# Order of the FFN layernorm, its hi/lo split and the router on VectorE, in the steady loop and in the last group

A Trainium2 kernel in raw Bass, reviewed for correctness before it was run.

## The reference

~~~python
import numpy as np
import jax
import jax.numpy as jnp
def _softmax(x, axis=-1):
    return jax.nn.softmax(x, axis=axis)
def _gelu(x):
    return jax.nn.gelu(x, approximate=True)
def _silu(x):
    return jax.nn.silu(x)
def _sigmoid(x):
    return jax.nn.sigmoid(x)
def _layernorm(x, axis=-1, eps=1e-05):
    m = jnp.mean(x, axis=axis, keepdims=True)
    v = jnp.var(x, axis=axis, keepdims=True)
    return (x - m) / jnp.sqrt(v + eps)
def _scatter_add(tgt, idx, src, axis=0):
    return tgt.at[idx].add(src)
def _segment_sum(src, seg, n):
    return jax.ops.segment_sum(src, seg, n)
kernel_name = 'mk_conv_attn_hybrid_d2_conv_nchw256_r4_436eb7'
def setup_inputs(seed: int=0):
    np.random.seed(seed)
    _w = jnp.asarray
    def _rec_inputs():
        import jax
        import jax.numpy as jnp
        _gk = jax.random.key(seed)
        x = -0.0003929 + 0.9999 * jax.random.normal(jax.random.fold_in(_gk, 1), (16, 64, 16, 16), jnp.float32)
        return x
    x = _rec_inputs()
    def _L0_conv_setup():
        import jax, jax.numpy as jnp
        import numpy as np
        B, D, LP, P = (16, 64, 16, 16)
        N = 64
        F = LP * P
        HID = 128
        NODE_SLICES = {'A': (0, 32), 'B': (32, 48), 'C': (48, 64)}
        EDGE_TYPES = [('A', 'B'), ('B', 'A'), ('A', 'C'), ('C', 'A'), ('B', 'C'), ('C', 'B'), ('A', 'A'), ('B', 'B'), ('C', 'C')]
        E = len(EDGE_TYPES)
        ks = jax.random.split(jax.random.key(seed), 8)
        s = lambda fan: 1.0 / np.sqrt(fan)
        return {'x': jax.random.normal(ks[0], (B, D, LP, P), jnp.float32), 'W1': jax.random.normal(ks[1], (D, N), jnp.float32) * s(D), 'b1': jnp.zeros((N,), jnp.float32), 'Wl': jax.random.normal(ks[2], (E, F, HID), jnp.float32) * s(F), 'bl': jnp.zeros((E, HID), jnp.float32), 'Wr': jax.random.normal(ks[3], (E, F, HID), jnp.float32) * s(F), 'Wf': jax.random.normal(ks[4], (HID, F), jnp.float32) * s(HID), 'bf': jnp.zeros((F,), jnp.float32), 'W2': jax.random.normal(ks[5], (N, D), jnp.float32) * s(N), 'b2': jnp.zeros((D,), jnp.float32), 'period': P}
    _L0_conv_all = _L0_conv_setup()
    _L0_conv_in = {k: v for k, v in _L0_conv_all.items() if k in ('W1', 'b1', 'Wl', 'bl', 'Wr', 'Wf', 'bf', 'W2', 'b2')}
    del _L0_conv_all
    def _L1_attn_setup():
        import jax, jax.numpy as jnp
        import numpy as np
        B, T, D = (4, 1024, 64)
        EXPAND, D_STATE = (2, 16)
        INNER = D * EXPAND
        key = jax.random.key(seed)
        ks = jax.random.split(key, 8)
        s = 0.02
        return {'x': jax.random.normal(ks[0], (B, T, D), jnp.float32), 'W_in': jax.random.normal(ks[1], (D, 2 * INNER), jnp.float32) * s, 'b_in': jnp.zeros((2 * INNER,), jnp.float32), 'W_conv': jax.random.normal(ks[2], (INNER, INNER), jnp.float32) * s, 'b_conv': jnp.zeros((INNER,), jnp.float32), 'A_log': jax.random.normal(ks[3], (INNER, D_STATE), jnp.float32) * 0.01, 'W_bc': jax.random.normal(ks[4], (INNER, 2 * D_STATE), jnp.float32) * s, 'b_bc': jnp.zeros((2 * D_STATE,), jnp.float32), 'W_dt': jax.random.normal(ks[5], (INNER, INNER), jnp.float32) * s, 'b_dt': jnp.zeros((INNER,), jnp.float32), 'W_out': jax.random.normal(ks[6], (INNER, D), jnp.float32) * s, 'b_out': jnp.zeros((D,), jnp.float32)}
    _L1_attn_all = _L1_attn_setup()
    _L1_attn_in = {k: v for k, v in _L1_attn_all.items() if k in ('W_in', 'b_in', 'W_conv', 'b_conv', 'A_log', 'W_bc', 'b_bc', 'W_dt', 'b_dt', 'W_out', 'b_out')}
    del _L1_attn_all
    def _L1_ffn_setup():
        import jax, jax.numpy as jnp
        import numpy as np
        TOP_K = 2
        LN_EPS = 1e-05
        key = jax.random.key(seed)
        ks = jax.random.split(key, 8)
        B, S, D, E, H = (16, 256, 64, 8, 256)
        x = jax.random.normal(ks[0], (B, S, D), dtype=jnp.float32)
        Wr = jax.random.normal(ks[1], (D, E), dtype=jnp.float32) * 0.1
        br = jnp.zeros((E,), dtype=jnp.float32)
        ln_g = jnp.ones((E, D), dtype=jnp.float32)
        ln_b = jnp.zeros((E, D), dtype=jnp.float32)
        W1 = jax.random.normal(ks[2], (E, D, H), dtype=jnp.float32) * (1.0 / np.sqrt(D))
        b1 = jnp.zeros((E, H), dtype=jnp.float32)
        W2 = jax.random.normal(ks[3], (E, H, D), dtype=jnp.float32) * (1.0 / np.sqrt(H))
        b2 = jnp.zeros((E, D), dtype=jnp.float32)
        return {'x': x, 'Wr': Wr, 'br': br, 'ln_g': ln_g, 'ln_b': ln_b, 'W1': W1, 'b1': b1, 'W2': W2, 'b2': b2}
    _L1_ffn_all = _L1_ffn_setup()
    _L1_ffn_in = {k: v for k, v in _L1_ffn_all.items() if k in ('Wr', 'br', 'ln_g', 'ln_b', 'W1', 'b1', 'W2', 'b2')}
    del _L1_ffn_all
    return {'x': x, 'L0_conv_W1': _L0_conv_in['W1'], 'L0_conv_b1': _L0_conv_in['b1'], 'L0_conv_Wl': _L0_conv_in['Wl'], 'L0_conv_bl': _L0_conv_in['bl'], 'L0_conv_Wr': _L0_conv_in['Wr'], 'L0_conv_Wf': _L0_conv_in['Wf'], 'L0_conv_bf': _L0_conv_in['bf'], 'L0_conv_W2': _L0_conv_in['W2'], 'L0_conv_b2': _L0_conv_in['b2'], 'L1_attn_W_in': _L1_attn_in['W_in'], 'L1_attn_b_in': _L1_attn_in['b_in'], 'L1_attn_W_conv': _L1_attn_in['W_conv'], 'L1_attn_b_conv': _L1_attn_in['b_conv'], 'L1_attn_A_log': _L1_attn_in['A_log'], 'L1_attn_W_bc': _L1_attn_in['W_bc'], 'L1_attn_b_bc': _L1_attn_in['b_bc'], 'L1_attn_W_dt': _L1_attn_in['W_dt'], 'L1_attn_b_dt': _L1_attn_in['b_dt'], 'L1_attn_W_out': _L1_attn_in['W_out'], 'L1_attn_b_out': _L1_attn_in['b_out'], 'L1_ffn_Wr': _L1_ffn_in['Wr'], 'L1_ffn_br': _L1_ffn_in['br'], 'L1_ffn_ln_g': _L1_ffn_in['ln_g'], 'L1_ffn_ln_b': _L1_ffn_in['ln_b'], 'L1_ffn_W1': _L1_ffn_in['W1'], 'L1_ffn_b1': _L1_ffn_in['b1'], 'L1_ffn_W2': _L1_ffn_in['W2'], 'L1_ffn_b2': _L1_ffn_in['b2']}
def reference(x, L0_conv_W1, L0_conv_b1, L0_conv_Wl, L0_conv_bl, L0_conv_Wr, L0_conv_Wf, L0_conv_bf, L0_conv_W2, L0_conv_b2, L1_attn_W_in, L1_attn_b_in, L1_attn_W_conv, L1_attn_b_conv, L1_attn_A_log, L1_attn_W_bc, L1_attn_b_bc, L1_attn_W_dt, L1_attn_b_dt, L1_attn_W_out, L1_attn_b_out, L1_ffn_Wr, L1_ffn_br, L1_ffn_ln_g, L1_ffn_ln_b, L1_ffn_W1, L1_ffn_b1, L1_ffn_W2, L1_ffn_b2):
    import jax
    import jax.numpy as jnp
    def _L0_conv_ref(x, W1, b1, Wl, bl, Wr, Wf, bf, W2, b2, period):
        import jax, jax.numpy as jnp
        import numpy as np
        B, D, LP, P = (16, 64, 16, 16)
        N = 64
        F = LP * P
        HID = 128
        NODE_SLICES = {'A': (0, 32), 'B': (32, 48), 'C': (48, 64)}
        EDGE_TYPES = [('A', 'B'), ('B', 'A'), ('A', 'C'), ('C', 'A'), ('B', 'C'), ('C', 'B'), ('A', 'A'), ('B', 'B'), ('C', 'C')]
        E = len(EDGE_TYPES)
        b = x.shape[0]
        h = jnp.einsum('bdlp,dn->bnlp', x, W1) + b1[None, :, None, None]
        hf = h.reshape(b, N, -1)
        xt = {t: hf[:, lo:hi] for t, (lo, hi) in NODE_SLICES.items()}
        mu = {t: v.mean(axis=1) for t, v in xt.items()}
        contribs = {t: [] for t in NODE_SLICES}
        for i, (s_t, d_t) in enumerate(EDGE_TYPES):
            c = (mu[s_t] @ Wl[i] + bl[i])[:, None, :] + jnp.einsum('bnf,fh->bnh', xt[d_t], Wr[i])
            contribs[d_t].append(c)
        outs = []
        for t in ('A', 'B', 'C'):
            o = jnp.mean(jnp.stack(contribs[t]), axis=0)
            o = jax.nn.relu(o) @ Wf + bf
            outs.append(o)
        out = jnp.concatenate(outs, axis=1)
        out = out.reshape(b, N, -1, period)
        y = jnp.einsum('bnlp,nd->bdlp', out, W2) + b2[None, :, None, None]
        return y
    def _L1_attn_ref(x, W_in, b_in, W_conv, b_conv, A_log, W_bc, b_bc, W_dt, b_dt, W_out, b_out):
        import jax, jax.numpy as jnp
        import numpy as np
        B, T, D = (4, 1024, 64)
        EXPAND, D_STATE = (2, 16)
        INNER = D * EXPAND
        x_proj = x @ W_in + b_in
        x_main, x_gate = jnp.split(x_proj, 2, axis=-1)
        x_conv = jax.nn.silu(x_main @ W_conv + b_conv)
        A = -jnp.exp(A_log)
        x_bc = x_conv @ W_bc + b_bc
        B_proj, C_proj = jnp.split(x_bc, 2, axis=-1)
        dt = jax.nn.softplus(x_conv @ W_dt + b_dt)
        def scan_step(h, inputs):
            x_t, dt_t, B_t, C_t = inputs
            A_bar = jnp.exp(dt_t[..., None] * A)
            B_bar = dt_t[..., None] * B_t[:, None, :]
            h_new = A_bar * h + B_bar * x_t[..., None]
            y_t = (h_new * C_t[:, None, :]).sum(axis=-1)
            return (h_new, y_t)
        tm = lambda a: jnp.swapaxes(a, 0, 1)
        h0 = jnp.zeros((x.shape[0], INNER, D_STATE), x_conv.dtype)
        _, y_seq = jax.lax.scan(scan_step, h0, (tm(x_conv), tm(dt), tm(B_proj), tm(C_proj)))
        y = jnp.swapaxes(y_seq, 0, 1)
        y = y * jax.nn.silu(x_gate)
        return y @ W_out + b_out
    def _L1_ffn_ref(x, Wr, br, ln_g, ln_b, W1, b1, W2, b2):
        import jax, jax.numpy as jnp
        import numpy as np
        TOP_K = 2
        LN_EPS = 1e-05
        B, S, D = x.shape
        N = B * S
        xt = x.reshape(N, D)
        logits = xt @ Wr + br
        probs = jax.nn.softmax(logits, axis=-1)
        top_p, top_idx = jax.lax.top_k(probs, TOP_K)
        weights = top_p / top_p.sum(axis=-1, keepdims=True)
        mu = xt.mean(axis=-1, keepdims=True)
        var = ((xt - mu) ** 2).mean(axis=-1, keepdims=True)
        xn = (xt - mu) * jax.lax.rsqrt(var + LN_EPS)
        xe = xn[None, :, :] * ln_g[:, None, :] + ln_b[:, None, :]
        h = jax.nn.gelu(jnp.einsum('end,edh->enh', xe, W1) + b1[:, None, :], approximate=False)
        y = jnp.einsum('enh,ehd->end', h, W2) + b2[:, None, :]
        y_tok = jnp.transpose(y, (1, 0, 2))
        sel = jnp.take_along_axis(y_tok, top_idx[:, :, None], axis=1)
        out = (weights[:, :, None] * sel).sum(axis=1)
        return out.reshape(B, S, D)
    def _gn(v, G=32, eps=1e-05):
        B_, C_, H_, W_ = v.shape
        g = v.reshape(B_, G, C_ // G, H_, W_)
        m = jnp.mean(g, axis=(2, 3, 4), keepdims=True)
        s = jnp.var(g, axis=(2, 3, 4), keepdims=True)
        return ((g - m) / jnp.sqrt(s + eps)).reshape(v.shape)
    def _ln_c(v, eps=1e-06):
        m = jnp.mean(v, axis=1, keepdims=True)
        s = jnp.var(v, axis=1, keepdims=True)
        return (v - m) / jnp.sqrt(s + eps)
    def _ln_t(v, eps=1e-05):
        m = jnp.mean(v, axis=-1, keepdims=True)
        s = jnp.var(v, axis=-1, keepdims=True)
        return (v - m) / jnp.sqrt(s + eps)
    def _to_tokens(v):
        B_, C_, H_, W_ = v.shape
        return v.reshape(B_, C_, H_ * W_).transpose(0, 2, 1)
    def _from_tokens(t, like):
        B_, C_, H_, W_ = like.shape
        return t.transpose(0, 2, 1).reshape(B_, C_, H_, W_)
    x = x + _L0_conv_ref(_gn(x), L0_conv_W1, L0_conv_b1, L0_conv_Wl, L0_conv_bl, L0_conv_Wr, L0_conv_Wf, L0_conv_bf, L0_conv_W2, L0_conv_b2, 16)
    t = _to_tokens(x)
    t = t + _L1_attn_ref(_ln_t(t), L1_attn_W_in, L1_attn_b_in, L1_attn_W_conv, L1_attn_b_conv, L1_attn_A_log, L1_attn_W_bc, L1_attn_b_bc, L1_attn_W_dt, L1_attn_b_dt, L1_attn_W_out, L1_attn_b_out)
    t = t + _L1_ffn_ref(_ln_t(t), L1_ffn_Wr, L1_ffn_br, L1_ffn_ln_g, L1_ffn_ln_b, L1_ffn_W1, L1_ffn_b1, L1_ffn_W2, L1_ffn_b2)
    x = _from_tokens(t, x)
    return x
_drawn_inputs = setup_inputs
def setup_inputs(seed=0):
    import zlib
    import numpy as np
    out = dict(_drawn_inputs(seed))
    spreads = {'L0_conv_b1': (0.0, 0.1),
     'L0_conv_bl': (0.0, 0.1),
     'L0_conv_bf': (0.0, 0.1),
     'L0_conv_b2': (0.0, 0.1),
     'L1_attn_b_in': (0.0, 0.8),
     'L1_attn_b_conv': (0.0, 0.8),
     'L1_attn_b_bc': (0.0, 0.8),
     'L1_attn_b_dt': (0.0, 0.8),
     'L1_attn_b_out': (0.0, 2.0),
     'L1_ffn_br': (0.0, 2.0),
     'L1_ffn_ln_g': (1.0, 0.6),
     'L1_ffn_ln_b': (0.0, 0.8),
     'L1_ffn_b1': (0.0, 2.0),
     'L1_ffn_b2': (0.0, 2.0)}
    factors = {'L1_attn_W_in': 8.0,
     'L1_attn_W_conv': 8.0,
     'L1_attn_A_log': 8.0,
     'L1_attn_W_bc': 8.0,
     'L1_attn_W_dt': 8.0,
     'L1_attn_W_out': 8.0,
     'L1_ffn_Wr': 8.0,
     'L1_ffn_W1': 8.0,
     'L1_ffn_W2': 8.0}
    for name, (base, spread) in spreads.items():
        noise = np.random.default_rng([zlib.crc32(name.encode()), seed]).standard_normal(out[name].shape)
        drawn = base * np.exp(spread * noise) if base else spread * noise
        out[name] = jnp.asarray(drawn.astype(out[name].dtype))
    for name, factor in factors.items():
        out[name] = (out[name] * factor).astype(out[name].dtype)
    return out
~~~

## The kernel before

This version passed the check below.

Parts that the change does not touch are left out, as marked.

~~~python
import concourse.bass as bass
from concourse import mybir
from contextlib import ExitStack
B, D, HW = 16, 64, 256
HALF = B // 2
G = HALF
T = 2 * HW
HID, NODES, NE = 128, 64, 9
NODE = {"A": (0, 32), "B": (32, 48), "C": (48, 64)}
EDGES = [("A", "B"), ("B", "A"), ("A", "C"), ("C", "A"), ("B", "C"), ("C", "B"), ("A", "A"), ("B", "B"), ("C", "C")]
INNER, ST = 128, 16
BLK = INNER // ST
NBLK = INNER // BLK
SLOTS = NBLK // 2
CHUNKS = 4
EXP, FH = 8, 256
KC = FH // 128
NROWS = EXP * KC + NE + 2 + 1 + 1 + 1 + EXP + 1 + EXP + EXP
EPS = 1e-5
R, _at = {}, 0
for _name, _n in (("b1", EXP * KC), ("bl", NE), ("b_in", 2), ("b_conv", 1), ("b_dt", 1),
                  ("b_out", 1), ("b2", EXP), ("cb2", 1), ("ln_g", EXP), ("ln_b", EXP)):
# ... lines 23 to 25 left out
SEMS = """ld_x0 ld_x1 ld_rows ld_wgn ld_wr ld_wl ld_wf ld_wssm ld_ffn ld_dup
# ... lines 27 to 39 left out
def build(nc, x, cW1, cb1, Wl, bl, Wr, Wf, bf, cW2, cb2, W_in, b_in, W_conv, b_conv, A_log, W_bc, b_bc,
          W_dt, b_dt, W_out, b_out, fWr, fbr, ln_g, ln_b, W1, b1, W2, b2, out):
    fp32, f32r = mybir.dt.float32, mybir.dt.float32r
    ALU = mybir.AluOpType
    ACT = mybir.ActivationFunctionType
    AX = mybir.AxisListType.X
    dt_dram = nc.dram_tensor("dt_scratch", (2, BLK, NBLK, T), fp32, kind="Internal").ap()
    u_dram = nc.dram_tensor("u_scratch", (2, BLK, NBLK, T), fp32, kind="Internal").ap()
    ctx = ExitStack()
    with ctx:
        def sb(name, shape, dt=fp32):
            return ctx.enter_context(nc.sbuf_tensor(name, shape, dt))
        S = {n: ctx.enter_context(nc.semaphore(n)) for n in SEMS}
# ... lines 53 to 118 left out
        RING = 6
# ... lines 120 to 164 left out
        P = ctx.enter_context(nc.psum_tensor("P", [128, 8, 512], fp32))
        BB = 2
        XD, XA, XB, XC, YS = 3, 4, 5, 6, 7
# ... lines 168 to 551 left out
        def dve_t1(eng, g, p):
            eng.wait_ge(S["po"], g + 1)
            v.scalar_tensor_tensor(out=t1[:, p, :], in0=P[:, XC, 0:HW], scalar=cols[:, R["b_out"]:R["b_out"] + 1],
                                   in1=res[:, slice(g * HW, g * HW + HW)], op0=ALU.add, op1=ALU.add).then_inc(S["t1"], 1)
        def dve_lnF(eng, g):
            eng.wait_ge(S["rs2"], g + 1)
            since(eng, "lg", 2 * g)
            v.tensor_tensor(tns[:, :], P[:, XB, 0:HW], rs2[:, :], ALU.mult).then_inc(S["tn"], 1)
        def dve_xn2(eng, g):
            eng.wait_ge(S["rq"], g + 1)
            since(eng, "xl2", g)
            for h in range(2):
                q = slice(64 * h, 64 * h + 64)
                v.tensor_tensor(xnt2[:, HW * h:HW * h + HW], P[q, XB, 0:HW], rqs[q, :], ALU.mult).then_inc(S["xn2"], 1)
            eng.wait_ge(S["xn2"], 2 * (g + 1))
            since(eng, "f1", EXP * KC * g)
            v.tensor_copy(X2[0:64, :], xnt2[:, :]).then_inc(S["xh2"], 1)
            eng.wait_ge(S["xh2"], g + 1)
            v.tensor_tensor(X2[64:128, :], xnt2[:, :], X2[0:64, :], ALU.subtract).then_inc(S["xl2"], 1)
        def dve_router1(eng, g):
            eng.wait_ge(S["lg"], 2 * (g + 1))
            since(eng, "dd", g)
            v.tensor_tensor(rt[:, 0], P[:, XB, HW:HW + 4 * EXP].rearrange("p (c e) -> p c e", e=EXP),
                            rep(brs[:, :], 1, 4), ALU.add).then_inc(S["lgb"], 1)
            eng.wait_ge(S["lgb"], g + 1)
            v.tensor_reduce(rv[:, 0], rt[:, 0], AX, ALU.max).then_inc(S["m1"], 1)
            eng.wait_ge(S["m1"], g + 1)
            since(eng, "ex", g)
            v.tensor_tensor(rt[:, 1], rt[:, 0], rep(rv[:, 0], 2, EXP), ALU.subtract).then_inc(S["dd"], 1)
        def dve_router2(eng, g):
            bc = lambda k: rep(rv[:, k], 2, EXP)
            eng.wait_ge(S["ex"], g + 1)
            v.scalar_tensor_tensor(out=rt[:, 3], in0=rt[:, 2], scalar=1.0, in1=rank[:, :, :], op0=ALU.is_ge, op1=ALU.mult).then_inc(S["s1"], 1)
            eng.wait_ge(S["s1"], g + 1)
            v.tensor_reduce(rv[:, 1], rt[:, 3], AX, ALU.max).then_inc(S["ms1"], 1)
            eng.wait_ge(S["ms1"], g + 1)
            v.tensor_tensor(rt[:, 4], rt[:, 3], bc(1), ALU.is_equal).then_inc(S["o1"], 1)
            eng.wait_ge(S["o1"], g + 1)
            v.scalar_tensor_tensor(out=rt[:, 5], in0=rt[:, 4], scalar=-2.0, in1=rt[:, 2], op0=ALU.mult, op1=ALU.add).then_inc(S["e2"], 1)
            eng.wait_ge(S["e2"], g + 1)
            v.tensor_reduce(rv[:, 2], rt[:, 5], AX, ALU.max).then_inc(S["m2"], 1)
            eng.wait_ge(S["m2"], g + 1)
            v.tensor_tensor(rt[:, 6], rt[:, 5], bc(2), ALU.is_equal).then_inc(S["s2"], 1)
            v.tensor_scalar(rv[:, 4], rv[:, 2], 1.0, None, ALU.add).then_inc(S["den"], 1)
            eng.wait_ge(S["s2"], g + 1)
            v.tensor_tensor(rt[:, 7], rt[:, 6], rank[:, :, :], ALU.mult).then_inc(S["s2r"], 1)
            eng.wait_ge(S["den"], g + 1)
            v.reciprocal(rv[:, 5], rv[:, 4]).then_inc(S["rden"], 1)
            eng.wait_ge(S["s2r"], g + 1)
            v.tensor_reduce(rv[:, 3], rt[:, 7], AX, ALU.max).then_inc(S["ms2"], 1)
            eng.wait_ge(S["ms2"], g + 1)
            v.tensor_tensor(rt[:, 8], rt[:, 7], bc(3), ALU.is_equal).then_inc(S["o2"], 1)
            eng.wait_ge(S["o2"], g + 1)
            v.tensor_tensor(rt[:, 9], rt[:, 8], bc(2), ALU.mult).then_inc(S["num"], 1)
            eng.wait_ge(S["num"], g + 1)
            v.tensor_tensor(rt[:, 10], rt[:, 9], rt[:, 4], ALU.add).then_inc(S["wt"], 1)
            eng.wait_ge(S["wt"], g + 1)
            eng.wait_ge(S["rden"], g + 1)
            v.tensor_tensor(rt[:, 11], rt[:, 10], bc(5), ALU.mult).then_inc(S["vhi"], 1)
            eng.wait_ge(S["vhi"], 2 * g + 1)
            w4 = rt[:, 11].rearrange("p (q h) e -> p q h e", h=2)
            since(eng, "wtr", 2 * g)
            v.tensor_copy(vv[:, :, :, 0, :].bitcast(f32r), w4).then_inc(S["vhi"], 1)
            eng.wait_ge(S["vhi"], 2 * g + 2)
            v.tensor_tensor(vv[:, :, :, 1, :], w4, vv[:, :, :, 0, :], ALU.subtract).then_inc(S["vlo"], 1)
        def dve_expert(eng, g, e):
            if e % 2 == 0:
                eng.wait_ge(S["f2"], EXP * KC * g + 2 * KC * (e // 2 + 1))
                eng.wait_ge(S["wb"], EXP // 2 * g + e // 2 + 1)
            since(eng, "acc", EXP * g + max(e - 3, 0))
            v.scalar_tensor_tensor(out=mes[:, e % 4, :], in0=P[:, (XC, XD)[e // 2 % 2], HW * (e % 2):HW * (e % 2) + HW],
                                   scalar=cols[:, R["b2"] + e:R["b2"] + e + 1], in1=wbs[:, e, :],
                                   op0=ALU.add, op1=ALU.mult).then_inc(S["me"], 1)
        @block.vector
        def _(eng):
            rv3 = res[:, :].rearrange("p (b f) -> p b f", b=HALF)
            for b in range(HALF):
                if b % (HALF // 2) == 0:
                    eng.wait_ge(S["ld_x%d" % (b // (HALF // 2))], 32)
                v.bn_stats(stats[:, b, :], rv3[:, b, :]).then_inc(S["gn_stat"], 1)
            eng.wait_ge(S["gn_stat"], HALF)
            for b in range(HALF):
                v.bn_aggr(mv[:, b, :], stats[:, b, :]).then_inc(S["gn_agg"], 1)
            eng.wait_ge(S["gn_agg"], HALF)
            eng.wait_ge(S["gn_avg"], 1)
            v.tensor_copy(gmean[:, :], P[:, 0, 0:HALF]).then_inc(S["gn_dev"], 1)
            eng.wait_ge(S["gn_dev"], 1)
            v.tensor_tensor(gdev[:, 0, :], mv[:, :, 0], gmean[:, :], ALU.subtract).then_inc(S["gn_dev"], 1)
            eng.wait_ge(S["gn_dev"], 2)
            v.tensor_tensor(gdev[:, 0, :], gdev[:, 0, :], gdev[:, 0, :], ALU.mult).then_inc(S["gn_dsq"], 1)
            eng.wait_ge(S["gn_dsq"], 1)
            v.tensor_tensor(gdev[:, 1, :], gdev[:, 0, :], mv[:, :, 1], ALU.add).then_inc(S["gn_dsq"], 1)
            eng.wait_ge(S["gn_rs"], 1)
            for b in range(HALF):
                v.tensor_scalar(gn[:, b, :], rv3[:, b, :], gmean[:, b:b + 1], grs[:, b:b + 1], ALU.subtract, ALU.mult).then_inc(S["gn_out"], 1)
            eng.wait_ge(S["k_ident"], 1)
            v.tensor_reduce(mask8[:, :], ident[:, :].rearrange("p (j e) -> p e j", e=BLK), AX, ALU.add).then_inc(S["k_mask"], 1)
            eng.wait_ge(S["ld_wssm"], 160)
            eng.wait_ge(S["k_mask"], 1)
            v.tensor_tensor(Asel[:, :, :], rep(Als[:, :], 2, BLK), rep(mask8[:, :], 1, ST), ALU.mult).then_inc(S["a_selx"], 1)
            def features(fh):
                for c in range(2):
                    eng.wait_ge(S["ht_mm"], 2 * fh + c + 1)
                    v.tensor_tensor(hT[:, fh].rearrange("p (h b) n -> p b h n", h=2)[:, 4 * c:4 * c + 4],
                                    P[:, 2 * fh + c, :].rearrange("p (b h n) -> p b h n", h=2, n=NODES),
                                    rep(rep(cb1s[:, :], 1, 2), 1, 4), ALU.add).then_inc(S["ht_ev"], 1)
            eng.wait_ge(S["ld_wgn"], 48)
            features(0)
            features(1)
            eng.wait_ge(S["ld_rows"], 17 * 16)
            v.tensor_copy(bbx[:, :, :], rep(bbc[:, :], 2, BLK)).then_inc(S["bbx"], 1)
            eng.wait_ge(S["ht_ev"], 4)
            for ti, t in enumerate("ABC"):
                lo, hi = NODE[t]
                for fh in range(2):
                    v.tensor_reduce(mu[:, ti, fh, :], hT[:, fh, :, lo:hi], AX, ALU.add).then_inc(S["mu_ready"], 1)
            eng.wait_ge(S["mu_ready"], 6)
            for ti, t in enumerate("ABC"):
                lo, hi = NODE[t]
                v.tensor_scalar(mu[:, ti], mu[:, ti], 1.0 / (hi - lo), None, ALU.mult).then_inc(S["mu_ready"], 1)
            eng.wait_ge(S["prep1"], 4)
            v.tensor_copy(bbcol[:, :], P[:, 7, 208:210]).then_inc(S["bbcol"], 1)
            v.tensor_copy(cols[:, :], P[:, 7, 0:NROWS]).then_inc(S["cols_ev"], 1)
            for h in range(2):
                v.tensor_copy(WmT2[:, h, :], P[:, 7, 128:192]).then_inc(S["wmt_ev"], 1)
            eng.wait_ge(S["cols_ev"], 1)
            for ti, t in enumerate("ABC"):
                e0, e1, e2 = (R["bl"] + i for i in node_edges(t))
                v.tensor_tensor(blsum[:, ti:ti + 1], cols[:, e0:e0 + 1], cols[:, e1:e1 + 1], ALU.add).then_inc(S["bls_ready"], 1)
            eng.wait_ge(S["bls_ready"], 3)
            for ti, t in enumerate("ABC"):
                e2 = R["bl"] + node_edges(t)[2]
                v.tensor_tensor(blsum[:, ti:ti + 1], blsum[:, ti:ti + 1], cols[:, e2:e2 + 1], ALU.add).then_inc(S["bls_ready"], 1)
            eng.wait_ge(S["bls_ready"], 6)
            eng.wait_ge(S["prep2"], 2)
            v.tensor_copy(WzH[:, :], P[:, 7, 0:128]).then_inc(S["wz_hi"], 1)
            by_sum = lambda w: w.rearrange("p (q c e) -> p q c e", q=4, c=4)
            by_block = lambda w: w.rearrange("p (c q e) -> p q c e", c=4, q=4)
            v.tensor_copy(by_sum(WgH[:, :]), by_block(Wins[:, INNER:2 * INNER])).then_inc(S["wz_hi"], 1)
            eng.wait_ge(S["wz_hi"], 2)
            v.tensor_tensor(WzL[:, :], P[:, 7, 0:128], WzH[:, :], ALU.subtract).then_inc(S["wz_lo"], 1)
            v.tensor_tensor(by_sum(WgL[:, :]), by_block(Wins[:, INNER:2 * INNER]), by_sum(WgH[:, :]), ALU.subtract).then_inc(S["wz_lo"], 1)
            v.tensor_tensor(bz[:, :], P[:, 7, 128:129], cols[:, R["b_conv"]:R["b_conv"] + 1], ALU.add).then_inc(S["bz"], 1)
            eng.wait_ge(S["a_exp"], 1)
            v.tensor_scalar(Aneg[:, :], Aexp[:, :], -1.0, None, ALU.mult).then_inc(S["a_neg"], 1)
            for i in range(2):
                v.tensor_copy(Wrep[:, i], rep(Wbcs[:, ST * i:ST * i + ST], 2, BLK)).then_inc(S["wbr"], 1)
            for ti, t in enumerate("ABC"):
                eng.wait_ge(S["c_mm"], 3)
                v.tensor_scalar(cT[:, ti, :], P[:, 6, B * ti:B * ti + B], blsum[:, ti:ti + 1], None, ALU.add).then_inc(S["c_ev"], 1)
            eng.wait_ge(S["c_ev"], 3)
            eng.wait_ge(S["o_mm"], 3)
            for ti, t in enumerate("ABC"):
                lo, hi = NODE[t]
                n = hi - lo
                bank, at = ((4, 0), (5, 0), (5, B * n))[ti]
                v.tensor_tensor(rT[:, :, lo:hi], P[:, bank, at:at + B * n].rearrange("p (b n) -> p b n", n=n),
                                rep(cT[:, ti, :], 2, n), ALU.add).then_inc(S["r_add"], 1)
            eng.wait_ge(S["k_zero"], 8)
            for k in range(4):
                v.tensor_copy(selS[:, k, BLK * k:BLK * k + BLK], mask8[:, :]).then_inc(S["k_selu"], 1)
            eng.wait_ge(S["k_sel"], 6)
            v.tensor_copy(selW[:, :, :], selWf[:, :, :, :].rearrange("p e h d -> p e (h d)")).then_inc(S["k_selw"], 1)
            eng.wait_ge(S["ld_wf"], 64)
            eng.wait_ge(S["ht_mm"], 4)
            def outputs(c):
                eng.wait_ge(S["out_mm"], c + 1)
                v.tensor_tensor(gn[:, 2 * c:2 * c + 2, :], P[:, c, :].rearrange("p (b f) -> p b f", f=HW),
                                rep(bfs[:, :], 1, 2), ALU.add).then_inc(S["out_ev"], 1)
            def residual(c):
                eng.wait_ge(S["y_mm"], c + 1)
                v.scalar_tensor_tensor(out=res[:, 512 * c:512 * c + 512], in0=P[:, 4 + c, :], scalar=cols[:, R["cb2"]:R["cb2"] + 1],
                                       in1=res[:, 512 * c:512 * c + 512], op0=ALU.add, op1=ALU.add).then_inc(S["res_ready"], 1)
            outputs(0)
            outputs(1)
            residual(0)
            outputs(2)
            residual(1)
            outputs(3)
            residual(2)
            residual(3)
            def body(i, p, nxt, nxt2, prev):
                q = 1 - p
                def experts(lo):
                    if prev is not None:
                        dve_expert(eng, prev, lo)
                        dve_expert(eng, prev, lo + 1)
                dve_slot(eng, i, 0)
                if prev is not None:
                    dve_gate(eng, prev)
                if nxt is not None:
                    dve_relu(eng, nxt)
                if prev is not None:
                    dve_t1(eng, prev, q)
                dve_slot(eng, i, 1)
                if prev is not None:
                    dve_lnF(eng, prev)
                if nxt2 is not None:
                    dve_xn(eng, nxt2)
                if prev is not None:
                    dve_router1(eng, prev)
                    dve_router2(eng, prev)
                    dve_xn2(eng, prev)
                if nxt2 is not None:
                    dve_xsplit(eng, nxt2)
                dve_slot(eng, i, 2)
                dve_slot(eng, i, 3)
                experts(0)
                dve_slot(eng, i, 4)
                experts(2)
                dve_slot(eng, i, 5)
                experts(4)
                dve_slot(eng, i, 6)
                dve_slot(eng, i, 7)
                experts(6)
            dve_xn(eng, 0, XA)
            dve_xsplit(eng, 0)
            dve_relu(eng, 0)
            step_input(eng, v, 0, 0)
            dve_xn(eng, 1)
            dve_xsplit(eng, 1)
            eng.wait_ge(S["prep2"], 3)
            v.tensor_tensor(b1c[:, :], P[:, XB, 0:EXP * KC], cols[:, R["b1"]:R["b1"] + EXP * KC], ALU.add).then_inc(S["b1c"], 1)
            for i in range(G):
                body(i, i % 2, i + 1 if i + 1 < G else None, i + 2 if i + 2 < G else None, i - 1 if i > 0 else None)
            dve_gate(eng, G - 1)
            dve_t1(eng, G - 1, 1)
            dve_lnF(eng, G - 1)
            dve_router1(eng, G - 1)
            dve_xn2(eng, G - 1)
            dve_router2(eng, G - 1)
            for e in range(EXP):
                dve_expert(eng, G - 1, e)
        def pe_sum(eng, g, k):
            eng.wait_ge(S["cm"], SLOTS * g + 2 * k + 2)
            if k == 0:
                since(eng, "yg", g)
                since(eng, "wb", EXP // 2 * min(g, G - 1))
            for q in range(4):
                n = 2 * k + q // 2
                last = pe.matmul(P[32 * q:32 * q + 32, YS, :], selS[:, k, :], hs[:, (SLOTS * g + n) % RING, q % 2, :],
                                 start=(k == 0), stop=(k == 3))
            last.then_inc(S["ysum"], 1)
        def pe_cenA(eng, g, bank=XD):
            since(eng, "me", EXP * (g - 3))
            pe.matmul(P[:, bank, 0:HW], cen_m[:, :], res[:, slice(g * HW, g * HW + HW)], start=True, stop=True).then_inc(S["cen1"], 1)
        def pe_varA(eng, g, bank=XD):
            eng.wait_ge(S["sq1"], g + 1)
            pe.matmul(P[:, bank, HW:T], avg_m[:, :], sq[:, :], start=True, stop=True).then_inc(S["var1"], 1)
        def pe_projz(eng, g):
            eng.wait_ge(S["xl1"], g + 1)
            since(eng, "sp_relu", g)
            since(eng, "gl", EXP * KC * (g - 2) - 1)
            pe.matmul(P[:, XA, :], WzH[:, :], Xs[:, :], start=True, stop=False)
            pe.matmul(P[:, XA, :], WzL[:, :], Xs[:, :], start=False, stop=True).then_inc(S["z_mm"], 1)
        def pe_projg(eng, g):
            since(eng, "cs", g)
            since(eng, "me", EXP * (g - 2) - 2)
            pe.matmul(P[:, XC, :], WgH[:, :], Xs[:, :], start=True, stop=False)
            pe.matmul(P[:, XC, :], WgL[:, :], Xs[:, :], start=False, stop=True).then_inc(S["g_mm"], 1)
        def pe_dtz(eng, g):
            eng.wait_ge(S["xc"], g + 1)
            pe.matmul(P[:, XA, :], Wdts[:, :], xc[:, g % 2, :], start=True, stop=True).then_inc(S["dtz_mm"], 1)
        def pe_b(eng, g):
            eng.wait_ge(S["xc"], g + 1)
            since(eng, "bm", SLOTS * g)
            pe.matmul(P[:, BB, :], Wrep[:, 0].rearrange("p s e -> p (s e)"), xc[:, g % 2, :], start=True, stop=True).then_inc(S["b_mm"], 1)
        def pe_c(eng, g):
            eng.wait_ge(S["sg"], g + 1)
            since(eng, "t1", g - 1)
            pe.matmul(P[:, XC, :], Wrep[:, 1].rearrange("p s e -> p (s e)"), xc[:, g % 2, :], start=True, stop=True).then_inc(S["c_rep_mm"], 1)
        def pe_po(eng, g):
            eng.wait_ge(S["yg"], g + 1)
            since(eng, "me", EXP * g)
            eng.wait_ge(S["sg"], so_far(g, 3))
            for h in range(2):
                last = pe.matmul(P[64 * h:64 * h + 64, XC, 0:HW], Wouts[:, :], ygs[:, HW * h:HW * h + HW], start=True, stop=True)
            last.then_inc(S["po"], 1)
        def pe_cenF(eng, g, p):
            eng.wait_ge(S["t1"], g + 1)
            since(eng, "gl", EXP * KC * g)
            pe.matmul(P[:, XB, 0:HW], cen_m[:, :], t1[:, p, :], start=True, stop=True).then_inc(S["cen2"], 1)
        def pe_varF(eng, g):
            eng.wait_ge(S["sq2"], g + 1)
            pe.matmul(P[:, XB, HW:T], avg_m[:, :], sq2[:, :], start=True, stop=True).then_inc(S["var2"], 1)
        def pe_router(eng, g):
            eng.wait_ge(S["tn"], g + 1)
            eng.wait_ge(S["lnq"], g + 1)
            for q in range(2):
                pe.matmul(P[:, XB, HW + 2 * EXP * q:HW + 2 * EXP * q + 2 * EXP], tns[:, 128 * q:128 * q + 128],
                          Wrt[:, :, :].rearrange("p h e -> p (h e)"), start=True, stop=True).then_inc(S["lg"], 1)
        def pe_wt(eng, g):
            eng.wait_ge(S["vlo"], g + 1)
            eng.wait_ge(S["xn1"], 2 * so_far(g, 4))
            since(eng, "me", EXP * g)
            for q in range(2):
                pe.transpose(P[0:32, XD, 128 * q:128 * q + 128], vv[:, q].rearrange("p h r e -> p (h r e)"), ident[:, :]).then_inc(S["wtr"], 1)
        def pe_wb(eng, g, r):
            if r == 0:
                eng.wait_ge(S["wtc"], g + 1)
            else:
                eng.wait_ge(S["wb"], EXP // 2 * g + r)
            for e in (2 * r, 2 * r + 1):
                pe.matmul(P[:, YS, HW * (e % 2):HW * (e % 2) + HW], selW[:, e, :], wT[:, :],
                          start=True, stop=True).then_inc(S["wb_mm"], 1)
        def pe_f1(eng, g, r):
            e, k = r // KC, r % KC
            if r == 0:
                eng.wait_ge(S["xl2"], g + 1)
                eng.wait_ge(S["sp_relu"], so_far(g, 2))
            if r == 1:
                eng.wait_ge(S["lgb"], g + 1)
            if r >= 2:
                eng.wait_ge(S["gl"], EXP * KC * g + r - 1)
            bank = (XA, XB)[r % 2]
            pe.matmul(P[:, bank, :], W1H[:, e, 128 * k:128 * k + 128], X2[:, :], start=True, stop=False)
            pe.matmul(P[:, bank, :], W1L[:, e, 128 * k:128 * k + 128], X2[:, :], start=False, stop=True).then_inc(S["f1"], 1)
        def pe_f2(eng, g, r):
            e, k = r // KC, r % KC
            eng.wait_ge(S["gl"], EXP * KC * g + r + 1)
            pair = r // (2 * KC)
            if r == 0:
                eng.wait_ge(S["cs"], so_far(g, 2))
            if r == 2 * KC:
                eng.wait_ge(S["wtc"], g + 1)
            if r % (2 * KC) == 0 and pair >= 2:
                eng.wait_ge(S["me"], EXP * g + 2 * (pair - 1))
            for h in range(2):
                last = pe.matmul(P[64 * h:64 * h + 64, (XC, XD)[pair % 2], HW * (e % 2):HW * (e % 2) + HW], W2s[:, e, k, :],
                                 hb[:, r % 4, HW * h:HW * h + HW], start=(k == 0), stop=(k == KC - 1))
            last.then_inc(S["f2"], 1)
        def pe_pair(eng, g, p):
            if p < EXP:
                pe_f1(eng, g, 2 * p)
                pe_f1(eng, g, 2 * p + 1)
            if p > 0:
                pe_f2(eng, g, 2 * p - 2)
                pe_f2(eng, g, 2 * p - 1)
        def pe_warm(eng, n, bank=YS):
            for _ in range(n):
                pe.matmul(P[:, bank, :], WzH[:, :], W1H[:, 0:2, :].rearrange("p e f -> p (e f)"), start=True, stop=True)
        @block.tensor
        def _(eng):
            eng.wait_ge(S["k_sel"], 6)
            eng.wait_ge(S["gn_agg"], HALF)
            pe.matmul(P[:, 0, 0:HALF], pair_m[:, :], mv[:, :, 0], start=True, stop=True).then_inc(S["gn_avg"], 1)
            eng.wait_ge(S["gn_dsq"], 2)
            pe.matmul(P[:, 0, 2 * HALF:3 * HALF], pair_m[:, :], gdev[:, 1, :], start=True, stop=True).then_inc(S["gn_var"], 1)
            eng.wait_ge(S["ld_wgn"], 48)
            eng.wait_ge(S["gn_ln"], 1)
            def features(fh):
                for b in range(HALF):
                    if fh == 0:
                        eng.wait_ge(S["gn_out"], b + 1)
                    last = pe.matmul(P[:, 2 * fh + b // 4, 128 * (b % 4):128 * (b % 4) + 128], gn[:, b, 128 * fh:128 * fh + 128],
                                     cW1bd[:, :], start=True, stop=True)
                    if b % 4 == 3:
                        last.then_inc(S["ht_mm"], 1)
            features(0)
            features(1)
            eng.wait_ge(S["k_ident"], 1)
            eng.wait_ge(S["ld_rows"], 17 * 16)
            pe.transpose(P[:, 7, 0:NROWS], rows[:, :], ident[0:NROWS, 0:NROWS]).then_inc(S["prep1"], 1)
            eng.wait_ge(S["ld_wssm"], 160)
            pe.transpose(P[:, 7, 128:192], Wins[0:64, 0:128], ident[0:64, 0:64]).then_inc(S["prep1"], 1)
            eng.wait_ge(S["a_selx"], 1)
            pe.matmul(P[:, 7, 192:192 + NBLK], Asel[:, :, :].rearrange("p s e -> p (s e)"), gsel[:, :], start=True, stop=True).then_inc(S["prep1"], 1)
            eng.wait_ge(S["bbx"], 1)
            pe.transpose(P[:, 7, 208:210], bbx[:, :, :].rearrange("p s e -> p (s e)"), ident[0:2, 0:2]).then_inc(S["prep1"], 1)
            eng.wait_ge(S["wrs_ready"], 6)
            eng.wait_ge(S["ht_ev"], 4)
            for ti, t in enumerate("ABC"):
                lo, hi = NODE[t]
                n = hi - lo
                bank, at = ((4, 0), (5, 0), (5, B * n))[ti]
                for fh in range(2):
                    last = pe.matmul(P[:, bank, at:at + B * n], Wrsum[:, ti, fh, :], hT[:, fh, :, lo:hi], start=(fh == 0), stop=(fh == 1))
                last.then_inc(S["o_mm"], 1)
            eng.wait_ge(S["wmt_ev"], 2)
            eng.wait_ge(S["a_exp"], 1)
            pe.matmul(P[:, 7, 0:128], WmT2[:, :, :].rearrange("p h d -> p (h d)"), Wcv[:, :], start=True, stop=True).then_inc(S["prep2"], 1)
            pe.matmul(P[:, 7, 128:129], Wcv[:, :], cols[:, R["b_in"]:R["b_in"] + 1], start=True, stop=True).then_inc(S["prep2"], 1)
            eng.wait_ge(S["ld_wl"], 32)
            eng.wait_ge(S["mu_ready"], 9)
            for ti, t in enumerate("ABC"):
                todo = [(i, fh) for i in node_edges(t) for fh in range(2)]
                for n, (i, fh) in enumerate(todo):
                    last = pe.matmul(P[:, 6, B * ti:B * ti + B], Wls[:, i, fh, :], mu[:, "ABC".index(EDGES[i][0]), fh, :],
                                     start=(n == 0), stop=(n == len(todo) - 1))
                last.then_inc(S["c_mm"], 1)
            eng.wait_ge(S["ld_wf"], 64)
            def outputs(c):
                eng.wait_ge(S["r_ready"], c // 2 + 1)
                for b in range(2 * c, 2 * c + 2):
                    for h in range(2):
                        last = pe.matmul(P[64 * h:64 * h + 64, c, HW * (b % 2):HW * (b % 2) + HW], rT[:, HALF * h + b, :], Wfs[:, :],
                                         start=True, stop=True)
                last.then_inc(S["out_mm"], 1)
            def mixed(c):
                eng.wait_ge(S["out_ev"], c + 1)
                pe.matmul(P[:, 4 + c, :], cW2bd[:, :], gn[:, 2 * c:2 * c + 2, :].rearrange("p b f -> p (b f)"), start=True, stop=True).then_inc(S["y_mm"], 1)
            outputs(0)
            outputs(1)
            eng.wait_ge(S["c_ev"], 3)
            eng.wait_ge(S["r_add"], 3)
            eng.wait_ge(S["wz_lo"], 2)
            eng.wait_ge(S["bz"], 1)
            mixed(0)
            outputs(2)
            mixed(1)
            outputs(3)
            eng.wait_ge(S["k_misc"], 14)
            eng.wait_ge(S["res_ready"], 1)
            pe_cenA(eng, 0, XA)
            mixed(2)
            mixed(3)
            pe_varA(eng, 0, XA)
            pe_projz(eng, 0)
            eng.wait_ge(S["res_ready"], 4)
            pe_projg(eng, 0)
            pe_cenA(eng, 1)
            pe_dtz(eng, 0)
            eng.wait_ge(S["wbr"], 2)
            pe_b(eng, 0)
            pe_c(eng, 0)
            pe_varA(eng, 1)
            eng.wait_ge(S["ld_ffn"], 32)
            for e in range(EXP):
                for k in range(KC):
                    last = pe.matmul(P[:, XB, KC * e + k:KC * e + k + 1], W1r[0:64, e, 128 * k:128 * k + 128],
# ... lines 982 to 1058 left out
_INS = [('x', 'x'), ('L0_conv_W1', 'cW1'), ('L0_conv_b1', 'cb1'), ('L0_conv_Wl', 'Wl'), ('L0_conv_bl', 'bl'),
# ... lines 1060 to 1065 left out
def kernel(**inputs):
# ... lines 1067 to 1072 left out
    for name, short in _INS:
        a = _np.ascontiguousarray(inputs[name])
        arrays[f"in_{name}"] = a
        args[short] = nc.dram_tensor(f"in_{name}", a.shape, _mybir.dt.from_np(a.dtype), kind="ExternalInput").ap()
    args["out"] = nc.dram_tensor("out_0", (B, D, 16, 16), _mybir.dt.float32, kind="ExternalOutput").ap()
# ... lines 1078 to 1081 left out
~~~

## The change

The FFN's first matmuls on group `g` need `X2`, the normalised tokens and their residual part, which `dve_xn2` produces. The change runs `dve_xn2` after `dve_lnF` and ahead of the long router chain, both in `body` and in the tail for group `G - 1`. TensorE can then receive `xl2` earlier.

~~~diff
--- before.py
+++ after.py
@@ -748,11 +748,11 @@
                     dve_lnF(eng, prev)
                 if nxt2 is not None:
                     dve_xn(eng, nxt2)
                 if prev is not None:
+                    dve_xn2(eng, prev)
                     dve_router1(eng, prev)
                     dve_router2(eng, prev)
-                    dve_xn2(eng, prev)
                 if nxt2 is not None:
                     dve_xsplit(eng, nxt2)
                 dve_slot(eng, i, 2)
                 dve_slot(eng, i, 3)
@@ -776,10 +776,10 @@
                 body(i, i % 2, i + 1 if i + 1 < G else None, i + 2 if i + 2 < G else None, i - 1 if i > 0 else None)
             dve_gate(eng, G - 1)
             dve_t1(eng, G - 1, 1)
             dve_lnF(eng, G - 1)
+            dve_xn2(eng, G - 1)
             dve_router1(eng, G - 1)
-            dve_xn2(eng, G - 1)
             dve_router2(eng, G - 1)
             for e in range(EXP):
                 dve_expert(eng, G - 1, e)
         def pe_sum(eng, g, k):
~~~

## The check

The check is the build for the chip, then a run in the instruction-level simulator with its race detector on. The run must end, and the outputs must be finite and agree with the reference within bounds. The ways it can end:

A. it passes
B. a data race: two accesses to the same memory (SBUF, PSUM or DRAM) that nothing orders, a PSUM bank conflict among them
C. a semaphore race: a wait that different increments can meet, or an increment or clear that is not ordered with a wait and can change what the wait sees
D. deadlock or hang: instructions wait on each other for ever, whether the build finds the cycle, the simulator stops, or the run times out
E. NaN or inf turns up in an output or on the way
F. wrong values: finite, but they differ from the reference by more than the check allows
G. a read of memory that was never written or still holds another tile's data, or an access out of bounds
H. the build refuses the kernel: no space, an operand or instruction that the hardware rules do not allow, or a check of the builder such as low-precision accumulation
I. the chip stops the program with an error

## The review, before the run

The arithmetic does not change. What changes is which waits stand in front of `dve_xn2`, so its operands come first.

**PSUM bank XB (bank 5), least trusted.** For one group the columns are used as follows.
- `pe_cenF` writes columns 0:256 with the centred tokens.
- `pe_varF` writes columns 256:512 with the variance.
- `dve_lnF` reads 0:256 and increments `tn`.
- `pe_router` writes 32 columns from 256 and increments `lg` twice.
- `dve_router1` reads those 32 columns.
- `dve_xn2` reads 0:256 again, in two instructions over partitions 0:64 and 64:128.

`pe_router` starts on `eng.wait_ge(S["tn"], g + 1)` and `eng.wait_ge(S["lnq"], g + 1)`. These order it after the `dve_lnF` read and, by its name, after ScalarE's read of the variance. Neither covers the read in `dve_xn2`.

Before the change, `dve_router1` ran first on VectorE, and its `eng.wait_ge(S["lg"], 2 * (g + 1))` held `dve_xn2` until both router matmuls had completed. That wait was the only visible ordering of the pair.

After the change, `dve_xn2` waits for `rq` at `g + 1`, its own `xl2` at `g`, and `f1` at `16 * g`. The last two belong to earlier groups. `rq` marks a scale that ScalarE appears to derive from the variance, and nothing shown makes it wait for `lg`.

The reverse order is also absent. `pe_router` cannot wait, even indirectly, for this group's `xn2`, `xh2` or `xl2`. The old order needed `lg` before `dve_xn2`, so such a wait would have deadlocked a version that passed.

With `g = 0`, `tn` reaches 1 and frees TensorE to write bank 5 at columns 256:288. VectorE goes on to read bank 5 at columns 0:256 on all four quadrants. Each read is 256 fp32 elements from PSUM, some hundreds of nanoseconds, and there are two. TensorE's router write falls in that window if `rq` is ready.

The columns are disjoint, but the Trainium skill's page "PSUM — Partial Sum Buffer" says that two engines on one bank and quadrant collide whatever the address. Elsewhere the kernel keeps to bank granularity: `dve_expert` waits for both experts of a pair before reading their shared bank, and `pe_f1` at `r == 1` waits for `lgb` before rewriting XB.

**Deadlock.** If ScalarE issued `rq` after the router's `ex`, the new order would make a cycle through `dd`. The ScalarE code is not shown. The old tail ran `dve_xn2` between `router1` and `router2`, where it can overlap `ex`, which suggests that `rq` comes earlier. The `f1` wait is safe: the previous group's `experts(6)` waited for all of its `f2`, which follow its `f1`.

**X2 and xnt2.** Reuse is guarded by `since(eng, "f1", EXP * KC * g)` and `since(eng, "xl2", g)`. Same-engine reads wait for `xn2` and `xh2`. Safe.

**Next writer of XB.** `pe_f1` at `r == 0` waits for `xl2`, and at `r == 1` for `lgb`, so both VectorE readers have finished. Safe.

**Semaphore counts.** `xn2` still rises by 2 per group, and `xh2`, `xl2`, `lgb` and `dd` by 1. Only the order moved. No wait can be met by another increment.

**Values and initialisation.** Router matmuls with `start=True` clear bits, not data, so columns 0:256 keep the centred tokens. `rqs` is guarded by `rq`. No shape, dtype or index changes, so the build has nothing new to refuse.

**Tail.** Group `G - 1` has the same order and the same exposure, but group 0 meets it first, in the body where `prev` is 0.

The race detector should report TensorE's router write against VectorE's `dve_xn2` read in bank 5.

A 0.07, B 0.85, C 0.01, D 0.04, E 0.005, F 0.01, G 0.005, H 0.005, I 0.005
Forecast: B

## The result

The version failed with a data race.

~~~text
PsumBankConflict: PSUM bank conflict (core 0): PE WRITE(P) and the earlier DVE READ(P) both use PSUM bank 5, partitions 0-31, and nothing orders them: the earlier instruction is DVE instruction #125 and engine PE is only synchronized with DVE instructions through #122. Two engines may not access one 2048-byte PSUM bank within the same 32-partition quadrant at the same time, reads included and whether or not their bytes overlap (here partitions 0-63 on DVE and 0-127 on PE): the bank is one single-ported RAM per partition and the hardware does not arbitrate. On trn2 the NEFF runs to completion and NRT reports TRAINIUM_NC_ERROR_TYPE_PSUM_COLLISION (NRT_EXEC_COMPLETED_WITH_ERR, code 1004), a colliding read can return corrupted data and a colliding Activation or DVE write is mostly dropped; measured for every pairing of a PE write, an Activation read or write and a DVE read or write in one block, clean across quadrants and across banks. Order the two with a semaphore wait, or put them on different banks. (neuron-cc's scheduler fences such pairs, in a pass concourse does not run; Tile serializes the accesses to each PSUM bank.)
Prior Instruction I-1990 : DVE TensorTensor wait:S[rq]>=1 out=[dt.float32@xnt2_set:[[512, 64], [1, 256]]] in=[dt.float32@P_set+2560:[[4096, 64], [1, 256]], dt.float32@rqs_set:[[256, 64], [1, 256]]] op=AluOpType.mult  update:S[xn2]++1
Current Instruction I-3297 :  PE Matmult wait:S[lnq]>=1 out=[dt.float32@P_set+2816:[[4096, 128], [1, 16]]] in=[dt.float32@Wrt_set:[[16, 128], [1, 16]], dt.float32@tns_set:[[256, 128], [1, 128]]] start_tensor_calc=True stop_tensor_calc=True tile_size=(128, 128) tile_position=(0, 0)  update:S[lg]++1
~~~

## The repair

A later version passed the same check. Against the failing version:

~~~diff
--- before.py
+++ after.py
@@ -565,19 +565,19 @@
                 v.tensor_tensor(xnt2[:, HW * h:HW * h + HW], P[q, XB, 0:HW], rqs[q, :], ALU.mult).then_inc(S["xn2"], 1)
             eng.wait_ge(S["xn2"], 2 * (g + 1))
             since(eng, "f1", EXP * KC * g)
             v.tensor_copy(X2[0:64, :], xnt2[:, :]).then_inc(S["xh2"], 1)
             eng.wait_ge(S["xh2"], g + 1)
             v.tensor_tensor(X2[64:128, :], xnt2[:, :], X2[0:64, :], ALU.subtract).then_inc(S["xl2"], 1)
         def dve_router1(eng, g):
             eng.wait_ge(S["lg"], 2 * (g + 1))
             since(eng, "dd", g)
-            v.tensor_tensor(rt[:, 0], P[:, XB, HW:HW + 4 * EXP].rearrange("p (c e) -> p c e", e=EXP),
+            v.tensor_tensor(rt[:, 0], P[:, XA, 0:4 * EXP].rearrange("p (c e) -> p c e", e=EXP),
                             rep(brs[:, :], 1, 4), ALU.add).then_inc(S["lgb"], 1)
             eng.wait_ge(S["lgb"], g + 1)
             v.tensor_reduce(rv[:, 0], rt[:, 0], AX, ALU.max).then_inc(S["m1"], 1)
             eng.wait_ge(S["m1"], g + 1)
             since(eng, "ex", g)
             v.tensor_tensor(rt[:, 1], rt[:, 0], rep(rv[:, 0], 2, EXP), ALU.subtract).then_inc(S["dd"], 1)
         def dve_router2(eng, g):
             bc = lambda k: rep(rv[:, k], 2, EXP)
             eng.wait_ge(S["ex"], g + 1)
@@ -830,21 +830,21 @@
         def pe_cenF(eng, g, p):
             eng.wait_ge(S["t1"], g + 1)
             since(eng, "gl", EXP * KC * g)
             pe.matmul(P[:, XB, 0:HW], cen_m[:, :], t1[:, p, :], start=True, stop=True).then_inc(S["cen2"], 1)
         def pe_varF(eng, g):
             eng.wait_ge(S["sq2"], g + 1)
             pe.matmul(P[:, XB, HW:T], avg_m[:, :], sq2[:, :], start=True, stop=True).then_inc(S["var2"], 1)
         def pe_router(eng, g):
             eng.wait_ge(S["tn"], g + 1)
-            eng.wait_ge(S["lnq"], g + 1)
+            eng.wait_ge(S["sp_relu"], so_far(g, 2))
             for q in range(2):
-                pe.matmul(P[:, XB, HW + 2 * EXP * q:HW + 2 * EXP * q + 2 * EXP], tns[:, 128 * q:128 * q + 128],
+                pe.matmul(P[:, XA, 2 * EXP * q:2 * EXP * q + 2 * EXP], tns[:, 128 * q:128 * q + 128],
                           Wrt[:, :, :].rearrange("p h e -> p (h e)"), start=True, stop=True).then_inc(S["lg"], 1)
         def pe_wt(eng, g):
             eng.wait_ge(S["vlo"], g + 1)
             eng.wait_ge(S["xn1"], 2 * so_far(g, 4))
             since(eng, "me", EXP * g)
             for q in range(2):
                 pe.transpose(P[0:32, XD, 128 * q:128 * q + 128], vv[:, q].rearrange("p h r e -> p (h r e)"), ident[:, :]).then_inc(S["wtr"], 1)
         def pe_wb(eng, g, r):
             if r == 0:
@@ -852,20 +852,18 @@
             else:
                 eng.wait_ge(S["wb"], EXP // 2 * g + r)
             for e in (2 * r, 2 * r + 1):
                 pe.matmul(P[:, YS, HW * (e % 2):HW * (e % 2) + HW], selW[:, e, :], wT[:, :],
                           start=True, stop=True).then_inc(S["wb_mm"], 1)
         def pe_f1(eng, g, r):
             e, k = r // KC, r % KC
             if r == 0:
                 eng.wait_ge(S["xl2"], g + 1)
-                eng.wait_ge(S["sp_relu"], so_far(g, 2))
-            if r == 1:
                 eng.wait_ge(S["lgb"], g + 1)
             if r >= 2:
                 eng.wait_ge(S["gl"], EXP * KC * g + r - 1)
             bank = (XA, XB)[r % 2]
             pe.matmul(P[:, bank, :], W1H[:, e, 128 * k:128 * k + 128], X2[:, :], start=True, stop=False)
             pe.matmul(P[:, bank, :], W1L[:, e, 128 * k:128 * k + 128], X2[:, :], start=False, stop=True).then_inc(S["f1"], 1)
         def pe_f2(eng, g, r):
             e, k = r // KC, r % KC
             eng.wait_ge(S["gl"], EXP * KC * g + r + 1)
~~~

## Which parts matter

Each of these was run through the same check:

- only the part of the repair at lines 574 to 574 (from `v.tensor_tensor(rt[:, 0], P[:, XB, HW:HW + 4 * EXP].rearrange("p (c e)`) of the failing version: failed with a data race, as before
- only the part of the repair at lines 839 to 841 (from `eng.wait_ge(S["lnq"], g + 1)`) of the failing version: gave wrong values ("output 0 (16, 64, 16, 16): relative error 2.137e-01 (under 2e-2 is asked for); farthest at (9, 61, 2, 12): 68.45681762695312 for -487.60101318359375")
- only the part of the repair at lines 861 to 862 (from `eng.wait_ge(S["sp_relu"], so_far(g, 2))`) of the failing version: failed with a data race, as before
- the repair without its part at lines 574 to 574 (from `v.tensor_tensor(rt[:, 0], P[:, XB, HW:HW + 4 * EXP].rearrange("p (c e)`) of the failing version: gave wrong values ("output 0 (16, 64, 16, 16): relative error 2.137e-01 (under 2e-2 is asked for); farthest at (9, 61, 2, 12): 68.45681762695312 for -487.60101318359375")
- the repair without its part at lines 839 to 841 (from `eng.wait_ge(S["lnq"], g + 1)`) of the failing version: failed with a data race, as before
- the repair without its part at lines 861 to 862 (from `eng.wait_ge(S["sp_relu"], so_far(g, 2))`) of the failing version: failed with a data race, as before

## Why

**The fault.** For group `g`, a TensorE write and a VectorE read of PSUM bank 5 (`XB`) are at issue, and the change removed the only thing that ordered them.

- On TensorE, `pe_router` writes `P[:, XB, HW + 2 * EXP * q:...]`. Its waits are `tn` and `lnq`.
- On VectorE, `dve_xn2` reads `P[q, XB, 0:HW]` twice, over partitions 0-63 and then 64-127. Its waits before these reads are `rq` and `since(eng, "xl2", g)`.

In the version that passed, `body` and the tail both ran `dve_router1` before `dve_xn2`. The first line of `dve_router1`, `eng.wait_ge(S["lg"], 2 * (g + 1))`, held VectorE until both router matmuls had completed, so it also protected the later read in `dve_xn2`. The wait was written for the logits, and the ordering of `dve_xn2` was a side effect of code order. Moving `dve_xn2` ahead lost it. In the other direction nothing exists either: `pe_router` is released by `tn`, which comes from `dve_lnF`, and no wait of its own covers `xn2`.

**The message.** `P_set+2560` is 5 × 512, so bank 5, column 0: the first `dve_xn2` read. `S[rq]>=1` makes it group 0. `P_set+2816` is 256 columns further, with 16 columns written: the `q = 0` router matmul, with `S[lnq]>=1`, also group 0. TensorE is known to be behind VectorE only through #122, while the read is #125. That fits #122 being the `dve_lnF` multiply that raises `tn`, with `dve_xn` in between, though the body of `dve_xn` is not printed. The bytes are disjoint, but the rule is per bank and quadrant.

**The repair.** It keeps the new order and moves the logits out of bank 5 into `XA`. It has three parts, and the runs show all three are needed.

- Lines 839 to 841 move the router write to `XA`. This removes the reported conflict: alone, this part no longer gave a race. It gave wrong values, because `dve_router1` still read `XB` from column 256, where the logits no longer are. The `lnq` wait gives way to `sp_relu`, since `XA` is now what the matmul overwrites.
- Line 574 makes `dve_router1` read `XA`. Without it the same wrong values appear, with the same error of 2.137e-01. Alone it leaves the original conflict, and the run raced.
- Lines 861 to 862 move the `lgb` wait from `r == 1` to `r == 0`, because `pe_f1` at `r == 0` is the one that overwrites `XA`. Without this part the run raced. By the code the pair is that write against the `dve_router1` read, as `xl2` now comes before `dve_router1`. The text of that race is not shown.

Dropping `sp_relu` from `pe_f1` is sound: `lgb` needs `lg`, and `lg` follows the `sp_relu` wait in `pe_router`. At `r == 1`, `XB` is free because `xl2` follows the `dve_xn2` reads.

This is a cure, not a silencing: the two accesses are in different banks, and the new use of `XA` is ordered at both ends.

**Not settled.** A smaller repair would be `eng.wait_ge(S["xn2"], 2 * (g + 1))` in `pe_router` (not run). It would delay the router until both reads end. The producer of `rq` is in lines left out. The message, which lists the `rq`-released read as the earlier instruction, and the repaired version, which passed with `dve_xn2` ahead of `dve_router1`, suggest this would not block.

## On a chip

Yes, if the two accesses overlap in time, which nothing prevents. The Trainium skill's page "PSUM — Partial Sum Buffer" reports that a TensorE write and a VectorE read on one bank and quadrant raise a collision even at disjoint columns: the run ends with status 1004 and the read can return wrong data, which here would go into `xnt2` and so into `X2`.

## The review in hindsight

The review named the fault, the pair of accesses, the bank and the letter. The deciding step was to ask what had ordered `dve_xn2` against `pe_router` before the change, and to find it in the `lg` wait of `dve_router1`, a different function. It then checked the reverse direction with a sound argument: a wait of `pe_router` on this group's `xn2` would have deadlocked the old order.

One side argument is weak: "The old tail ran `dve_xn2` between `router1` and `router2`, where it can overlap `ex`, which suggests that `rq` comes earlier." In that old tail `dve_router1` had already raised `dd` before `dve_xn2` waited for `rq`, so the order works whether ScalarE issues `rq` before or after `ex`. It says nothing about the cycle in question. The tool message is better evidence for group 0: the read released by `rq` is listed as earlier than the router matmul, so `rq` did not depend on `lg`, and hence not on `ex`. The forecast does not rest on this point.

## What to carry to other kernels

When instructions are reordered on one engine, list every wait that used to stand before the moved block, including waits inside neighbouring functions, and ask which other buffers each one was protecting. Do this per PSUM bank and 32-partition quadrant, not per column: an unordered write to unused columns still conflicts with another engine's read elsewhere in the same bank and quadrant. When a value is moved to another bank to fix it, check the writer, the reader, the writer's wait for that bank's earlier readers and the wait of that bank's next writer together; here each part left out gave wrong values or a race.
